# A change to a kernel

A Trainium2 kernel in raw Bass. Each change is traced through the code before it is run; then its result is given, and at the end why.

## The inputs

The reference program's inputs, by name, type and shape:

~~~text
L0_attn_x: float32 [16, 256, 128]
L0_attn_mask: int32 [4, 256]
L0_attn_Wq: float32 [128, 128]
L0_attn_bq: float32 [128]
L0_attn_Wk: float32 [128, 128]
L0_attn_bk: float32 [128]
L0_attn_Wv: float32 [128, 128]
L0_attn_bv: float32 [128]
L0_attn_Wo: float32 [128, 128]
L0_attn_bo: float32 [128]
L0_ffn_w_router: float32 [16, 128]
L0_ffn_gate_up_proj: float32 [16, 128, 512]
L0_ffn_down_proj: float32 [16, 256, 128]
L0_ffn_w_gate: float32 [256, 128]
L0_ffn_w_up: float32 [256, 128]
L0_ffn_w_down: float32 [128, 256]
~~~

## The kernel

This version passes the check below. Parts that the changes do not touch are left out, as marked.

~~~python
from contextlib import ExitStack
import concourse.bass as bass
from concourse import mybir
F32 = mybir.dt.float32
BF16 = mybir.dt.bfloat16
I32 = mybir.dt.int32
U32 = mybir.dt.uint32
ALU = mybir.AluOpType
ACT = mybir.ActivationFunctionType
AX = mybir.AxisListType.X
P = 128
EPS = 1e-5
EPS_DEN = 1e-6
RSQRT_MAGIC = float(0x5F3759DF)
def live(index, count):
    return not isinstance(index, int) or 0 <= index < count
def at_least(eng, sem, count):
    if not isinstance(count, int) or count > 0:
        eng.wait_ge(sem, count)
def run_steps(eng, body, first, lo, hi, last, unroll, ring):
    assert (hi - lo) % unroll == 0 and unroll % ring == 0
    for s in range(first, last):
        body(s, s % ring)
def run_quads(eng, body, first, lo, hi, last):
    assert (hi - lo) % 2 == 0
    for q in range(first, last):
        for k in range(4):
            body(q, k, q % 2)
def tiles(first, count=1):
    return bass.ds(first, count) if not isinstance(first, int) else slice(first, first + count)
def flat(ap):
    return ap.rearrange("p a b -> p (a b)")
class Series:
    def __init__(self, eng, sem, base):
        self.eng, self.sem, self.count = eng, sem, base
    def done(self, ins):
        ins.then_inc(self.sem, 1)
        self.count = self.count + 1
    def wait(self):
        at_least(self.eng, self.sem, self.count)
# ... lines 41 to 46 left out
    yield series.done(fused(out=ve, in0=sq_even, scalar=width * EPS, in1=sq_odd, op0=ALU.add, op1=ALU.add))
    series.wait()
    yield series.done(fused(out=t, in0=t, scalar=0.25, in1=t, op0=ALU.mult, op1=ALU.mult))
    yield series.done(tensor(mean2, mean_even, mean_odd, ALU.add))
    series.wait()
    yield series.done(fused(out=ve, in0=ve, scalar=1.0 / width, in1=t, op0=ALU.mult, op1=ALU.add))
# ... lines 53 to 59 left out
    yield series.done(fused(out=t, in0=t, scalar=-10.0 / 3.0, in1=t, op0=ALU.add, op1=ALU.mult))
    series.wait()
    yield series.done(fused(out=y, in0=t, scalar=5.0, in1=y, op0=ALU.add, op1=ALU.mult))
# ... lines 63 to 65 left out
    yield series.done(fused(out=t, in0=t, scalar=-27.0 / 1024.0, in1=ve, op0=ALU.mult, op1=ALU.mult))
    series.wait()
    yield series.done(fused(out=rs, in0=t, scalar=0.5625, in1=y, op0=ALU.add, op1=ALU.mult))
# ... lines 69 to 74 left out
        yield fused(out=nm, in0=mean2, scalar=-0.5, in1=rs, op0=ALU.mult, op1=ALU.mult)
RSTD_STEPS = 13
ALLOC_STEPS = 17
def finish(steps):
    for ins in steps:
        pass
    return ins
def build(nc, x, w_att, b_qkv, bo, w_ffn, gate_up, down, out):
    B, S, D = out.shape
    NH = 16
    HD = D // NH
    E = w_ffn.shape[1] % D
    F = gate_up.shape[1] // (2 * E)
    FC = F // P
    NTOK = B * S
    NT = NTOK // P
    TPB = S // P
    ST = (NTOK + E * (P - 1)) // P
    GT = 4
    NG = NT // GT
    QUADS = -(-ST // 4)
    GD = GT * D
    KVW = NH * HD * HD
    CW = D + NH
    assert D == P and TPB == 2 and NT % GT == 0
    RW = 2 * D + 4
    SCALE, SHIFT, TOKEN = 2 * D, 2 * D + 1, 2 * D + 2
    x_dram = x.rearrange("p (t d) -> p t d", d=D)
    out_rows = out.rearrange("b s d -> (b s) d")
    sorted_rows = nc.dram_tensor("sorted_rows", (ST * P, RW), F32, kind="Internal").ap()
    sorted_tiles = sorted_rows.rearrange("(j p) d -> p j d", p=P)
    cleared_rows = sorted_rows.rearrange("(p j) d -> p j d", p=P)
    with ExitStack() as ctx:
        def sb(name, shape, dt=F32):
            return ctx.enter_context(nc.sbuf_tensor(name, shape, dt))
        def sem(name):
            return ctx.enter_context(nc.semaphore(name))
        col_index = sb("col_index", [P, P])
        row_index = sb("row_index", [P, 1])
        row_start = sb("row_start", [P, 1])
        ident = sb("ident", [P, P])
        upto = sb("upto", [P, P])
        ones = sb("ones", [P, E])
        before_bf = sb("before_bf", [P, P], BF16)
        ones_bf = sb("ones_bf", [P, P], BF16)
        from_last = sb("from_last", [P, E])
        row_index_less = sb("row_index_less", [P, 1])
        head_start = sb("head_start", [P, CW])
        in_head = sb("in_head", [P, CW])
        head_mask = sb("head_mask", [P, CW])
        wait_taker = sb("wait_taker", [P, 1])
        w_qkvo = sb("w_qkvo", [P, 4 * D])
        w_qkv, w_o = w_qkvo[:, 0:3 * D], w_qkvo[:, 3 * D:4 * D]
        w_all = sb("w_ffn", [P, 2 * F + FC * D + E])
        w_g, w_u = w_all[:, 0:F], w_all[:, F:2 * F]
        w_d = w_all[:, 2 * F:2 * F + FC * D].rearrange("p (c d) -> p c d", d=D)
        w_r = w_all[:, 2 * F + FC * D:2 * F + FC * D + E]
        neg_mean = sb("neg_mean", [P, P])
        mean_row = sb("mean_row", [1, P])
        b_row = sb("b_row", [1, 3 * D])
        w_exp = sb("w_exp", [P, E, 2 * F])
        w_exp_down = sb("w_exp_down", [P, E, FC, D])
        bias = sb("bias", [P, D])
        bias_left = sb("bias_left", [P, D])
        bias_part = sb("bias_part", [P, 3, D], BF16)
        bias_rows = sb("bias_rows", [P, D], BF16)
        rows = sb("rows", [P, ST, RW])
        stats = sb("stats", [P, NT, 6])
        rs1 = sb("rs1", [P, NT])
# ... lines 144 to 170 left out
        hT = sb("hT", [P, FC, GD])
# ... lines 172 to 206 left out
        pair = [ctx.enter_context(nc.psum_tensor(f"banks{2 * i}", [P, 1024], F32)) for i in range(4)]
        bank = [pair[i // 2][:, 512 * (i % 2):512 * (i % 2 + 1)] for i in range(8)]
        CHUNKS = [(0, 4), (4, NT)]
        LOADS = [(0, 4), (4, 16), (16, NT)]
# ... lines 211 to 260 left out
        s_h = sem("shared_h")
        s_sh = sem("shared_down")
        s_sh_out = sem("shared_stored")
        s_logit = sem("logits_ready")
        s_top = sem("top_found")
        s_route = sem("routing_steps")
        s_chosen = sem("expert_chosen")
        s_rank = sem("ranks_counted")
        s_alloc = sem("allocation_steps")
        s_slot = sem("slots_ready")
        s_tanh = sem("half_tanh_ready")
        s_score = sem("score_ready")
        s_scale = sem("scales_ready")
        s_scattered = sem("rows_scattered")
        s_tile_rank = sem("tile_ranks_ready")
        s_tile_row = sem("tile_ranks_turned")
        s_experts = sem("tile_experts_ready")
        s_quad = [sem(f"quad_loaded{i}") for i in range(4)]
        s_loaded = sem("slot_quads_loaded")
        s_xs = sem("xs_ready")
        s_xs_t = sem("xs_transposed")
        s_xsT = sem("xsT_ready")
        s_wn = sem("expert_weights_copied")
        s_gue = sem("expert_gate_up")
        s_silue = sem("expert_silu")
        s_he = sem("expert_h_ready")
        s_de = sem("expert_down")
# ... lines 288 to 294 left out
        CH = 6
        Z_READ, S_READ = [2, 1], [3, 2]
        SN = RSTD_STEPS + 1
        EXTRA, MAINS_FROM = 2, 12
        SQ = RSTD_STEPS + 1
        NORM_STEPS = [4, 3, 2, 1]
        ADDED_BY_POOL = 4 * (QUADS - 2)
        ps_qkv = [bank[0], bank[1]]
        ps_s = [pair[1], pair[2]]
        ps_xT, ps_o = bank[6], bank[7]
        ps_t2, ps_r, ps_y2, ps_rank = bank[6], bank[0], bank[1], bank[7]
        ps_g, ps_u = [bank[2], bank[3]], [bank[4], bank[5]]
        ps_gue, ps_ye, ps_xs = [bank[2], bank[3]], [bank[0], bank[1]], bank[6]
        ps_turn = bank[5]
        block = ctx.enter_context(nc.Block())
        @block.sync
        def _(sp):
            sp.dma_start(w_qkvo[:], w_att).then_inc(s_w, 16)
            for c, (t0, t1) in enumerate(LOADS):
                sp.dma_start(rows[:, t0:t1, 0:D], x_dram[:, t0:t1, :]).then_inc(s_x[c], 16)
            sp.dma_start(w_all[:], w_ffn).then_inc(s_w2, 16)
            sp.wait_ge(s_zero, 1)
            for j in range(0, ST, ST - NT):
                n = min(ST - NT, ST - j)
                sp.dma_start(cleared_rows[:, j:j + n, :], rows[:, NT:NT + n, :]).then_inc(s_cleared, 16)
            for e in range(0, E, 4):
                sp.dma_start(w_exp[:, e:e + 4, :],
                             gate_up[:, e * 2 * F:(e + 4) * 2 * F].rearrange("h (e f) -> h e f", f=2 * F)
                             ).then_inc(s_wexp, 16)
                sp.dma_start(w_exp_down[:, e:e + 4, :, :],
                             down[:, e * FC * D:(e + 4) * FC * D].rearrange("f (e c h) -> f e c h", c=FC, h=D)
                             ).then_inc(s_wexp, 16)
            sp.wait_ge(s_scattered, 16 * NT)
            quads = [(q, min(q + 4, ST)) for q in range(0, ST, 4)]
            for n, (j0, j1) in enumerate(quads):
                if n >= 4:
                    sp.wait_ge(s_quad[n % 4], 16 * (n // 4))
                    sp.sem_inc(s_loaded, 1)
                sp.dma_start(rows[:, j0:j1, :], sorted_tiles[:, j0:j1, :]).then_inc(s_quad[n % 4], 16)
            for n in range(len(quads), len(quads) + 4):
                sp.wait_ge(s_quad[n % 4], 16 * (n // 4))
                sp.sem_inc(s_loaded, 1)
        @block.gpsimd
        def _(pool):
            whole = dict(allow_small_or_imprecise_dtypes=True)
            nc.gpsimd.iota(col_index[:], [[1, P]], 0, 0, **whole).then_inc(s_iota, 1)
            nc.gpsimd.iota(row_index[:], [[0, 1]], 0, 1, **whole).then_inc(s_iota, 1)
            nc.gpsimd.iota(row_index_less[:], [[0, 1]], 1 - HD, 1, **whole)
            nc.gpsimd.iota(head_start[:, 0:D].rearrange("p (h d) -> p h d", h=NH), [[HD, NH], [0, HD]], 0, 0, **whole)
            nc.gpsimd.iota(head_start[:, D:CW], [[HD, NH]], 0, 0, **whole).then_inc(s_iota, 1)
            nc.gpsimd.iota(row_start[:], [[0, 1]], 0, P, **whole).then_inc(s_iota, 1)
            nc.gpsimd.memset(bias_rows[:], 0.0).then_inc(s_bias_clear, 1)
            nc.gpsimd.memset(rows[:, NT:ST, :], 0.0).then_inc(s_zero, 1)
            nc.gpsimd.iota(rows[:, 0:NT, TOKEN], [[-P, NT]], NTOK, -1, **whole)
            nc.gpsimd.memset(rows[:, 0:NT, TOKEN + 1], 0.0)
            def step1(t, u):
                pool.wait_ge(s_elu, 2 * (t + 1))
                at_least(pool, s_att, t - 3)
                nc.gpsimd.tensor_tensor(qk[:, u, :], ex[:, u % 2, :], rl[:, u % 2, :], ALU.add).then_inc(s_qk, 1)
                pool.wait_ge(s_qk, t + 1)
                pool.wait_ge(s_v, t + 1)
                at_least(pool, s_s, t - 2)
                k = qk[:, u, D:2 * D].rearrange("p (h o d) -> p h o d", h=NH, o=1).to_broadcast([P, NH, HD, HD])
                v = vv[:, u % 2, 0:D].rearrange("p (h m o) -> p h m o", h=NH, o=1).to_broadcast([P, NH, HD, HD])
                nc.gpsimd.tensor_tensor(kv[:, u, :].rearrange("p (h m d) -> p h m d", h=NH, m=HD),
                                        k, v, ALU.mult).then_inc(s_kv, 1)
            run_steps(pool, step1, 0, 4, 28, NT, 8, 4)
            for g in range(NG):
                u = g % 2
                own = slice(GT * g, GT * (g + 1))
                pool.wait_ge(s_tanh, g + 1)
                nc.gpsimd.tensor_scalar(score[:, u, :], half_tanh[:], 0.5, 0.5,
                                        ALU.mult, ALU.add).then_inc(s_score, 1)
                pool.wait_ge(s_score, g + 1)
                pos = slice(GT * (g + 1), GT * (g + 2))
                nc.gpsimd.tensor_tensor(rows[:, own, SCALE], rstd2[:, 0, pos], score[:, u, :],
                                        ALU.mult).then_inc(s_scale, 1)
                nc.gpsimd.tensor_tensor(rows[:, own, SHIFT], nmean2[:, 0, pos], score[:, u, :],
                                        ALU.mult).then_inc(s_scale, 1)
                pool.wait_ge(s_scale, 2 * g + 2)
                pool.wait_ge(s_sh_out, g + 1)
                pool.wait_ge(s_slot, g + 1)
                if g == 0:
                    pool.wait_ge(s_cleared, 16 * len(range(0, ST, ST - NT)))
                for t in range(GT * g, GT * (g + 1)):
                    nc.gpsimd.indirect_dma_start(
                        out=sorted_rows, out_offset=bass.IndirectOffsetOnAxis(ap=slot_i[:, t:t + 1], axis=0),
                        in_=rows[:, t, :], in_offset=None).then_inc(s_scattered, 16)
            for j in range(ST + 1):
                if j < ADDED_BY_POOL:
                    r = flat(rows[:, j:j + 1, 0:D])
                    pool.wait_ge(s_yn, j + 1)
                    nc.gpsimd.tensor_tensor(r, r, yn[:, j % 4, :], ALU.add).then_inc(s_fin, 1)
                if j > 0:
                    if j <= ADDED_BY_POOL:
                        pool.wait_ge(s_fin, j)
                    else:
                        pool.wait_ge(s_fin_last, j - ADDED_BY_POOL)
                    nc.gpsimd.indirect_dma_start(
                        out=out_rows, out_offset=bass.IndirectOffsetOnAxis(ap=token_i[:, j - 1:j], axis=0),
                        in_=rows[:, j - 1, 0:D], in_offset=None,
                        bounds_check=NTOK - 1, oob_is_err=False).then_inc(s_out, 16)
            pool.wait_ge(s_out, 16 * ST)
        @block.scalar
        def _(act):
            act.dma_start(b_row[:], b_qkv).then_inc(s_b, 16)
            act.dma_start(bias[:], bo.rearrange("(o d) -> o d", o=1).to_broadcast([P, D])).then_inc(s_bias, 16)
            def bias_row(n):
                if n:
                    act.wait_ge(s_bias_left, n)
                nc.scalar.copy(bias_part[:, n, :], (bias_left if n else bias)[:]).then_inc(s_bias_part, 1)
                act.wait_ge(s_bias_part, n + 1)
                row = slice(32 * n, 32 * n + 1)
                nc.scalar.copy(bias_rows[row, :], bias_part[row, n, :]).then_inc(s_bias_rows, 1)
            act.wait_ge(s_bias, 16)
            act.wait_ge(s_bias_clear, 1)
            bias_row(0)
            def step1(t, u):
                if live(t + 4, NT):
                    at = t + 4
                    act.wait_ge(s_norm1, len(CHUNKS) if not isinstance(t, int) else
                                1 + max(c for c, (t0, _) in enumerate(CHUNKS) if t0 <= at))
                    at_least(act, s_xn_t, t + 3)
                    nc.scalar.activation(xn[:, u % 2, :], flat(rows[:, tiles(at), 0:D]), ACT.Identity,
                                         bias=nm1[:, tiles(at)], scale=rs1[:, tiles(at)]).then_inc(s_xn, 1)
                if live(t + 3, NT):
                    act.wait_ge(s_xn_t, t + 4)
                    at_least(act, s_qkv, t + 2)
                    if u % 2 and live(t, NT):
                        act.wait_ge(s_q_t, t + 1)
                    nc.scalar.copy(xnT[:, (u + 3) % 2, :], ps_xT[:, 0:D]).then_inc(s_xnT, 1)
                if t in (-2, 0):
                    bias_row(1 if t else 2)
                if u % 2 and live(t, NT):
                    act.wait_ge(s_q_t, t + 1)
                    at_least(act, s_carried, t - 1)
                    nc.scalar.copy(qT[:], ps_xT[:, D:2 * D]).then_inc(s_qT, 2)
                if live(t - 2, NT):
                    act.wait_ge(s_att_t, t - 1)
                    at_least(act, s_y, t - 2)
                    nc.scalar.copy(attT[:], ps_o[:, 0:D]).then_inc(s_attT, 1)
                if live(t + 2, NT):
                    act.wait_ge(s_qkv, t + 3)
                    at_least(act, s_qk, t + 1)
                    nc.scalar.activation(neg[:, u % 2, :], ps_qkv[u % 2][:, 0:2 * D], ACT.Relu, scale=-1.0).then_inc(s_neg, 1)
                    nc.scalar.activation(rl[:, u % 2, :], ps_qkv[u % 2][:, 0:2 * D], ACT.Relu).then_inc(s_elu, 1)
                    act.wait_ge(s_neg, t + 3)
                    nc.scalar.activation(ex[:, u % 2, :], neg[:, u % 2, :], ACT.Exp, scale=-1.0).then_inc(s_elu, 1)
                    at_least(act, s_kv, t + 1)
                    nc.scalar.copy(vv[:, u % 2, 0:D], ps_qkv[u % 2][:, 2 * D:3 * D]).then_inc(s_v, 1)
                if live(t - 2, NT):
                    act.wait_ge(s_y, t - 1)
                    nc.scalar.copy(flat(rows[:, tiles(t - 2), D:2 * D]), ps_o[:, D:2 * D]).then_inc(s_y_out, 1)
            def step2(s, u):
                if live(s, NG):
                    for f in range(FC):
                        act.wait_ge(s_gu, 2 * s + 1 + f)
                        at_least(act, s_h, 2 * s - 1 + f)
                        nc.scalar.activation(silu_g[:, f, :], ps_g[f][:], ACT.Silu).then_inc(s_silu, 1)
                if live(s + 1, NG):
                    act.wait_ge(s_xm_t, s + 2)
                    at_least(act, s_logit, s)
                    nc.scalar.copy(xmT[:, (u + 1) % 2, :], ps_t2[:]).then_inc(s_xmT, 1)
                if live(s + 3, NG):
                    act.wait_ge(s_norm2, s + 4)
                    for k in range(GT):
                        c = tiles(GT * (s + 3) + k)
                        ins = nc.scalar.activation(
                            ya[:, (u + 1) % 2, k * D:(k + 1) * D], flat(rows[:, c, D:2 * D]),
                            ACT.Identity, bias=nmean2[:, 1, c], scale=rstd2[:, 1, c])
                        if k % 2:
                            ins.then_inc(s_ya, 1)
                if live(s + 2, NG):
                    act.wait_ge(s_norm2, s + 4)
                    at_least(act, s_xm_t, s + 1)
                    for k in range(GT):
                        c = tiles(GT * (s + 3) + k)
                        ins = nc.scalar.activation(
                            xm[:, u % 2, k * D:(k + 1) * D], flat(rows[:, tiles(GT * (s + 2) + k), 0:D]),
                            ACT.Identity, bias=nmean2[:, 0, c], scale=rstd2[:, 0, c])
                    ins.then_inc(s_xm, 1)
                if live(s, NG):
                    act.wait_ge(s_top, s + 1)
                    at_least(act, s_score, s)
                    nc.scalar.activation(half_tanh[:], top[:, u, :], ACT.Tanh, scale=0.5).then_inc(s_tanh, 1)
                    act.wait_ge(s_sh, s + 1)
                    nc.scalar.copy(rows[:, tiles(GT * s, GT), D:2 * D],
                                   ps_y2[:].rearrange("p (t d) -> p t d", d=D)).then_inc(s_sh_out, 1)
            run_steps(act, step1, -4, 4, 28, NT - 2, 8, 4)
            step2(-3, 1)
            step1(NT - 2, 2)
            step1(NT - 1, 3)
            step2(-2, 0)
            step1(NT, 0)
            step1(NT + 1, 1)
            run_steps(act, step2, -1, 1, 5, NG, 2, 2)
            act.wait_ge(s_experts, 1)
            act.wait_ge(s_wexp, 16 * (E // 4) * 2)
            def step3(q, u, parity):
                j = 4 * q + u
                if live(j + 4, ST):
                    e = act.value_load(tile_expert[0:1, tiles(j + 4)], min_val=0, max_val=E - 1)
                    if u == 0:
                        act.wait_ge(s_loaded, q + 2)
                    at_least(act, s_xs_t, j + 3)
                    r = rows[:, tiles(j + 4), :]
                    nc.scalar.activation(xs[:, u % 2, :], flat(r[:, :, 0:D]), ACT.Identity,
                                         bias=flat(r[:, :, SHIFT:SHIFT + 1]),
                                         scale=flat(r[:, :, SCALE:SCALE + 1])).then_inc(s_xs, 1)
                if live(j + 3, ST):
                    act.wait_ge(s_xs_t, j + 4)
                    at_least(act, s_gue, j + 2)
                    nc.scalar.copy(xsT[:, (u + 1) % 2, :], ps_xs[:, 0:D]).then_inc(s_xsT, 1)
                if live(j + 2, ST):
                    act.wait_ge(s_gue, j + 3)
                    at_least(act, s_he, j + 1)
                    nc.scalar.activation(silu_e[:, u % 2, :], ps_gue[u % 2][:, 0:F], ACT.Silu).then_inc(s_silue, 1)
                if live(j + 4, ST):
                    nc.scalar.copy(w_now[:, u % 2, :], flat(w_exp[:, bass.ds(e, 1), :])).then_inc(s_wn, 1)
            run_quads(act, step3, -1, 1, 9, 12)
        @block.vector
        def _(dve):
            setup = Series(dve, s_setup, 0)
            dve.wait_ge(s_iota, 2)
            nc.vector.tensor_scalar(ident[:], col_index[:], row_index[:], None, ALU.is_equal).then_inc(s_const, 1)
            nc.vector.memset(mean_row[:], 1.0 / D)
            nc.vector.memset(neg_mean[:], -1.0 / D).then_inc(s_mean, 1)
            def stats_of(t0, t1):
                for t in range(t0, t1):
                    yield nc.vector.bn_stats(stats[:, t, :], rows[:, t, 0:D])
            def norm_chunk(c, series):
                r = slice(*CHUNKS[c])
                return rstd_steps(nc, series, [stats[:, r, n] for n in range(6)], D,
                                  [scratch1[:, n, r] for n in range(4)], rs1[:, r], nm1[:, r], raised=True)
# ... lines 529 to 549 left out
            def left_of_bias(n):
                dve.wait_ge(s_bias_part, n + 1)
                if n:
                    dve.wait_ge(s_bias_left, n)
                nc.vector.tensor_tensor(bias_left[:], (bias_left if n else bias)[:], bias_part[:, n, :],
                                        ALU.subtract).then_inc(s_bias_left, 1)
# ... lines 556 to 570 left out
            def step1(t, u, others=iter(()), between=3):
                def other(count=between):
                    for _ in range(count):
                        next(others, None)
                multiplied = S_READ[u % 2]
                if live(t, NT):
                    dve.wait_ge(s_z, t + 1)
                    nc.vector.tensor_tensor(zq[:], ps_qkv[u % 2][:, 3 * D:4 * D], qk[:, u, 0:D],
                                            ALU.mult).then_inc(s_chain, 1)
                    other()
                if u % 2 == 0 and live(t, NT):
                    nc.vector.tensor_tensor(carry[:], ps_qkv[0][:, 0:CW], head_mask[:], ALU.mult).then_inc(s_chain, 1)
                    other()
                if live(t - 1, NT):
                    dve.wait_ge(s_chain, CH * (t - 1) + S_READ[1 - u % 2] + 3)
                    nc.vector.reciprocal(rden[:], rden[:]).then_inc(s_recip, 1)
                    other()
                if live(t, NT):
                    dve.wait_ge(s_s, t + 1)
                    nc.vector.tensor_tensor(
                        prod[:].rearrange("p (h m d) -> p h m d", h=NH, m=HD),
                        ps_s[u % 2][:].rearrange("p (h m d) -> p h m d", h=NH, m=HD),
                        qk[:, u, 0:D].rearrange("p (h o d) -> p h o d", h=NH, o=1).to_broadcast([P, NH, HD, HD]),
                        ALU.mult).then_inc(s_chain, 1)
                    other()
                if live(t - 1, NT):
                    dve.wait_ge(s_recip, t)
                    dve.wait_ge(s_chain, CH * t)
                    at_least(dve, s_att_t, t - 2)
                    nc.vector.tensor_tensor(att[:, 1 - u % 2, :].rearrange("p (h m) -> p h m", h=NH),
                                            num[:].rearrange("p (h m) -> p h m", h=NH),
                                            rden[:].rearrange("p (h o) -> p h o", o=1).to_broadcast([P, NH, HD]),
                                            ALU.mult).then_inc(s_att, 1)
                    other()
                if live(t, NT):
                    dve.wait_ge(s_chain, CH * t + Z_READ[u % 2])
                    nc.vector.tensor_reduce(den[:], zq[:].rearrange("p (h d) -> p h d", h=NH), AX,
                                            ALU.add).then_inc(s_chain, 1)
                    other()
                    dve.wait_ge(s_chain, CH * t + multiplied)
                    at_least(dve, s_att, t)
                    nc.vector.tensor_reduce(num[:], prod[:].rearrange("p (n d) -> p n d", d=HD), AX,
                                            ALU.add).then_inc(s_chain, 1)
                    other()
                    dve.wait_ge(s_chain, CH * t + multiplied + 1)
                    if u % 2 == 0:
                        nc.vector.tensor_scalar(rden[:], den[:], EPS_DEN, None, ALU.add).then_inc(s_chain, 1)
                        other()
                    else:
                        dve.wait_ge(s_carried, t + 1)
                        nc.vector.scalar_tensor_tensor(out=rden[:], in0=den[:], scalar=EPS_DEN,
                                                       in1=ps_xT[:, 3 * D:2 * D + CW],
                                                       op0=ALU.add, op1=ALU.add).then_inc(s_chain, 1)
                        other()
                        dve.wait_ge(s_chain, CH * t + multiplied + 2)
                        nc.vector.tensor_tensor(num[:], num[:], ps_xT[:, 2 * D:3 * D], ALU.add).then_inc(s_chain, 1)
                        other()
                other(99)
            def slot_steps(g, u):
# ... lines 630 to 633 left out
                def wide(ap):
                    return ap.rearrange("p (o e) -> p o e", o=1).to_broadcast([P, GT, E])
# ... lines 636 to 650 left out
                sr.wait()
                ends = flat(all_ends[:, tiles(g + 1), :])
                yield sr.done(scalar(ends, given[:], flat(all_ends[:, tiles(g), E - 1:E]), None, ALU.add))
                sr.wait()
                yield sr.done(tensor(shift_new[:], ends, room[:, now, :], ALU.subtract))
# ... lines 656 to 664 left out
                sr.wait()
                yield sr.done(tensor(slot_of[:], slot_of[:], chosen[:, now, :, :], ALU.mult))
                sr.wait()
                yield sr.done(nc.vector.tensor_reduce(slot[:], slot_of[:], AX, ALU.add))
                sr.wait()
                yield nc.vector.tensor_copy(slot_i[:, tiles(GT * g, GT)], slot[:]).then_inc(s_slot, 1)
            def h_and_choice_steps(s, u):
                logits = ps_r[:, 0:GT * E].rearrange("p (k e) -> p k e", e=E)
                def h(f):
                    dve.wait_ge(s_silu, 2 * s + 1 + f)
                    at_least(dve, s_sh, s)
                    return nc.vector.tensor_tensor(hT[:, f, :], silu_g[:, f, :], ps_u[f][:], ALU.mult).then_inc(s_h, 1)
                final = isinstance(s, int) and s == NG - 1
                if not final:
                    yield h(0)
                dve.wait_ge(s_logit, s + 1)
                yield nc.vector.tensor_reduce(top[:, u, :], logits, AX, ALU.max).then_inc(s_top, 1)
                if not final:
                    yield h(1)
                dve.wait_ge(s_top, s + 1)
                yield nc.vector.tensor_tensor(
                    is_top[:], logits, top[:, u, :].rearrange("p (k o) -> p k o", o=1).to_broadcast([P, GT, E]),
                    ALU.is_equal).then_inc(s_route, 1)
                dve.wait_ge(s_route, 3 * s + 1)
                yield nc.vector.tensor_tensor(
                    is_top[:], is_top[:], from_last[:].rearrange("p (o e) -> p o e", o=1).to_broadcast([P, GT, E]),
                    ALU.mult).then_inc(s_route, 1)
                dve.wait_ge(s_route, 3 * s + 2)
                yield nc.vector.tensor_reduce(first_top[:], is_top[:], AX, ALU.max).then_inc(s_route, 1)
                dve.wait_ge(s_route, 3 * s + 3)
                yield nc.vector.tensor_tensor(
                    chosen[:, u, :, :], is_top[:],
                    first_top[:].rearrange("p (k o) -> p k o", o=1).to_broadcast([P, GT, E]),
                    ALU.is_equal).then_inc(s_chosen, 1)
                if final:
                    yield h(0)
                    yield h(1)
            def prepare_steps(s, u):
                norm = Series(dve, s_series2, SN * (s + 3))
                if isinstance(s, int) and s <= 0:
                    dve.wait_ge(s_y_out, NT if s == 0 else GT * (s + 4))
                if live(s + 3, NG):
                    for k in range(GT):
                        ins = nc.vector.bn_stats(stats2[:, 1, k, :], flat(rows[:, tiles(GT * (s + 3) + k), D:2 * D]))
                        if k < GT - 1 or live(s + 2, NG):
                            yield ins
                if live(s + 2, NG):
                    for half in range(2):
                        dve.wait_ge(s_ya, 2 * (s + 2) + 1 + half)
                        xg = rows[:, tiles(GT * (s + 2) + 2 * half, 2), 0:D]
                        yield nc.vector.tensor_tensor(
                            xg, xg, ya[:, u % 2, 2 * half * D:2 * (half + 1) * D].rearrange("p (t d) -> p t d", d=D),
                            ALU.add).then_inc(s_x1, 1)
                    dve.wait_ge(s_x1, 2 * (s + 3))
                    nc.vector.memset(wait_taker[:], 0.0)
                    for k in range(GT):
                        ins = nc.vector.bn_stats(stats2[:, 0, k, :], flat(rows[:, tiles(GT * (s + 2) + k), 0:D]))
                        if k < GT - 1:
                            yield ins
                kinds = slice(0 if live(s + 2, NG) else 1, 2 if live(s + 3, NG) else 1)
                if kinds.start < kinds.stop:
                    norm.done(ins)
                    yield ins
                    c = tiles(GT * (s + 3), GT)
                    steps = rstd_steps(nc, norm, [stats2[:, kinds, :, n] for n in range(6)], D,
                                       [scratch2[:, n, kinds, :] for n in range(4)],
                                       rstd2[:, kinds, c], nmean2[:, kinds, c])
                    for n, ins in enumerate(steps):
                        if n == RSTD_STEPS:
                            ins.then_inc(s_norm2, 1)
                        yield ins
            def step2(s, u):
                slots = slot_steps(s - 1, 1 - u) if live(s - 1, NG) else iter(())
                mains = h_and_choice_steps(s, u) if live(s, NG) else iter(())
                for n, ins in enumerate(prepare_steps(s, u)):
                    for _ in range(EXTRA if n == GT - 1 else 1):
                        next(slots, None)
                    if n >= MAINS_FROM and (n - MAINS_FROM) % 2 == 0:
                        next(mains, None)
                for ins in slots:
                    pass
                for ins in mains:
                    pass
            run_steps(dve, step1, 0, 4, 28, 28, 8, 4)
            step1(NT - 4, 0, prepare_steps(-3, 1))
            step1(NT - 3, 1)
            step1(NT - 2, 2, prepare_steps(-2, 0))
            step1(NT - 1, 3)
            step1(NT, 0)
            run_steps(dve, step2, -1, 1, 5, NG + 1, 2, 2)
            dve.wait_ge(s_slot, NG)
            dve.wait_ge(s_iota, 4)
            setup.done(nc.vector.tensor_scalar(flat(passed[:]), flat(all_ends[:, 1:, :]), row_start[:], None, ALU.is_le))
            setup.wait()
            nc.vector.tensor_reduce(tile_rank[:], flat(passed[:]), AX, ALU.add).then_inc(s_tile_rank, 1)
            dve.wait_ge(s_tile_row, 1)
            setup.done(nc.vector.tensor_copy(tile_expert[:], ps_turn[0:1, 0:P]))
            setup.wait()
            nc.vector.tensor_scalar(tile_expert[:], tile_expert[:], E - 1, None, ALU.bitwise_and).then_inc(s_experts, 1)
            norms3 = {}
            def step3(q, u, parity):
                j = 4 * q + u
                def norm_step(count=1):
                    for _ in range(count):
                        next(norms3["steps"], None)
                if u == 0 and live(q - 1, QUADS):
                    n = min(4, ST - 4 * (q - 1)) if isinstance(q, int) else 4
                    norm = Series(dve, s_series3, SQ * (q - 1))
                    norms3["n"] = n
                    norms3["steps"] = norm_quad(q, n, norm, 1 - parity)
                elif u == 0:
                    norms3["steps"] = iter(())
                if live(j - 8, ST):
                    i = tiles(j - 8)
                    if u == 0:
                        dve.wait_ge(s_series3, SQ * (q - 1))
                    if live(j - 12, ST):
                        dve.wait_ge(s_fin, min(j - 11, ADDED_BY_POOL) if isinstance(j, int) else j - 11)
                    nc.vector.tensor_scalar(yn[:, u, :], flat(rows[:, i, D:2 * D]), rstd3[:, parity, u:u + 1],
                                            nmean3[:, parity, u:u + 1], ALU.mult, ALU.add).then_inc(s_yn, 1)
                if u:
                    norm_step()
                at_least(dve, s_sum, min(j, ST) if isinstance(j, int) else j)
                if live(j + 2, ST):
                    dve.wait_ge(s_silue, j + 3)
                    at_least(dve, s_de, j + 1)
                    nc.vector.tensor_tensor(hT_e[:, u % 2, :], silu_e[:, u % 2, :], ps_gue[u % 2][:, F:2 * F],
                                            ALU.mult).then_inc(s_he, 1)
                if u:
                    norm_step()
                if live(j - 1, ST):
                    nc.vector.bn_stats(stats3[:, (u + 3) % 4, :],
                                       flat(rows[:, tiles(j - 1), D:2 * D])).then_inc(s_stats3, 1)
                norm_step()
                if live(j - 8, ST) and isinstance(j, int) and j - 8 >= ADDED_BY_POOL:
                    dve.wait_ge(s_yn, j - 7)
                    nc.vector.tensor_tensor(flat(rows[:, i, 0:D]), flat(rows[:, i, 0:D]), yn[:, u, :],
                                            ALU.add).then_inc(s_fin_last, 1)
                if live(j, ST):
                    r = flat(rows[:, tiles(j), D:2 * D])
                    dve.wait_ge(s_de, j + 1)
                    nc.vector.tensor_tensor(r, ps_ye[u % 2][:, 0:D], r, ALU.add).then_inc(s_sum, 1)
                norm_step(NORM_STEPS[u])
                if u == 3:
                    norm_step(20)
            def norm_quad(q, n, norm, parity):
                dve.wait_ge(s_stats3, min(4 * q, ST) if isinstance(q, int) else 4 * q)
                for ins in rstd_steps(nc, norm, [stats3[:, 0:n, k] for k in range(6)], D,
                                      [scratch3[:, k, 0:n] for k in range(4)], rstd3[:, parity, 0:n],
                                      nmean3[:, parity, 0:n]):
                    last = ins
                    yield ins
                norm.done(last)
                c = tiles(4 * (q - 1), n)
                yield nc.vector.tensor_scalar(token_i[:, c], rows[:, c, TOKEN], -1.0, float(NTOK),
                                              ALU.mult, ALU.add)
            run_quads(dve, step3, -1, 3, 11, QUADS + 2)
        @block.tensor
        def _(pe):
            def step1(t, u):
                odd = u % 2
                if live(t, NT):
                    pe.wait_ge(s_qk, t + 1)
                    pe.wait_ge(s_v, t + 1)
                    if isinstance(t, int) and t == 0:
                        pe.wait_ge(s_const, 4)
                    ins = nc.tensor.matmul(ps_qkv[u % 2][:, 3 * D:4 * D], upto[:], qk[:, u, D:2 * D],
                                           start=True, stop=True)
                    if not odd:
                        ins = nc.tensor.matmul(ps_qkv[0][:, 0:CW], qk[:, u, D:2 * D], vv[:, 0, :],
                                               start=True, stop=True)
                    ins.then_inc(s_z, 1)
                    pe.wait_ge(s_kv, t + 1)
                    at_least(pe, s_chain, CH * (t - 2) + S_READ[odd])
                    for half in range(2):
                        cols = slice(half * 512, (half + 1) * 512)
                        ins = nc.tensor.matmul(ps_s[u % 2][:, cols], upto[:], kv[:, u, cols], start=True, stop=True)
                    ins.then_inc(s_s, 1)
                if not odd and live(t - 1, NT):
                    pe.wait_ge(s_chain, CH * t)
                if live(t + 3, NT):
                    pe.wait_ge(s_xn, t + 4)
                    at_least(pe, s_xnT, t + 3)
                    nc.tensor.transpose(ps_xT[:, 0:D], xn[:, (u + 3) % 2, :], ident[:]).then_inc(s_xn_t, 1)
                if odd and live(t, NT):
                    nc.tensor.transpose(ps_xT[:, D:2 * D], qk[:, u, 0:D], ident[:]).then_inc(s_q_t, 2)
                if live(t - 2, NT):
                    pe.wait_ge(s_att, t - 1)
                    at_least(pe, s_y_out, t - 2)
                    nc.tensor.transpose(ps_o[:, 0:D], att[:, u % 2, :], ident[:]).then_inc(s_att_t, 1)
                if live(t + 2, NT):
                    pe.wait_ge(s_xnT, t + 3)
                    if isinstance(t, int) and t == -2:
                        pe.wait_ge(s_folded, 1)
                    at_least(pe, s_chain, CH * t + Z_READ[odd])
                    nc.tensor.matmul(ps_qkv[u % 2][:, 0:3 * D], xnT[:, u % 2, :], w_qkv,
                                     start=True, stop=True).then_inc(s_qkv, 1)
                if live(t - 2, NT):
                    pe.wait_ge(s_attT, t - 1)
                    if t == 2:
                        pe.wait_ge(s_const, 2)
                        pe.wait_ge(s_bias_rows, 3)
                    nc.tensor.matmul(ps_o[:, D:2 * D], ones_bf[:], bias_rows[:],
                                     start=True, stop=False)
                    nc.tensor.matmul(ps_o[:, D:2 * D], attT[:], w_o, start=False, stop=True).then_inc(s_y, 1)
                if odd and live(t, NT):
                    pe.wait_ge(s_qT, t + 1)
                    pe.wait_ge(s_chain, CH * (t - 1) + Z_READ[0])
                    nc.tensor.matmul(ps_xT[:, 2 * D:2 * D + CW], qT[:], carry[:], start=True, stop=True
                                     ).then_inc(s_carried, 2)
# ... lines 875 to 877 left out
            pe.wait_ge(s_w, 16)
            nc.tensor.matmul(ps_s[0][:, 0:3 * D], neg_mean[:], w_qkv, start=False, stop=True).then_inc(s_fold, 1)
            pe.wait_ge(s_const, 1)
            run_steps(pe, step1, -3, 4, 28, NT + 2, 8, 4)
            def step2(s, u):
                def gate_up_of(f):
                    if live(s, NG):
                        at_least(pe, s_h, 2 * s - 1 + f)
                        nc.tensor.matmul(ps_g[f][:], w_g[:, f * P:(f + 1) * P], xmT[:, u % 2, :],
                                         start=True, stop=True)
                        nc.tensor.matmul(ps_u[f][:], w_u[:, f * P:(f + 1) * P], xmT[:, u % 2, :],
                                         start=True, stop=True).then_inc(s_gu, 1)
                if live(s, NG):
                    pe.wait_ge(s_xmT, s + 1)
                gate_up_of(0)
                if live(s, NG):
                    at_least(pe, s_chosen, s)
                    for k in range(GT):
                        ins = nc.tensor.matmul(ps_r[:, k * E:(k + 1) * E], xmT[:, u % 2, k * P:(k + 1) * P],
                                               w_r, start=True, stop=True)
                    ins.then_inc(s_logit, 1)
                gate_up_of(1)
                if live(s + 1, NG):
                    pe.wait_ge(s_xm, s + 2)
                    at_least(pe, s_xmT, s + 1)
                    for k in range(GT):
                        ins = nc.tensor.transpose(ps_t2[:, k * P:(k + 1) * P],
                                                  xm[:, (u + 1) % 2, k * D:(k + 1) * D], ident[:])
                    ins.then_inc(s_xm_t, 1)
                def rank():
                    n = GT * E
                    pick = chosen[:, u, :, :].rearrange("p k e -> p (k e)")
                    pe.wait_ge(s_chosen, s + 1)
                    nc.tensor.matmul(ps_rank[:, 0:n], before_bf[:], pick, start=True, stop=False)
                    for k in range(1, GT):
                        nc.tensor.matmul(ps_rank[:, k * E:n], ones_bf[:], pick[:, 0:n - k * E],
                                         start=False, stop=k == GT - 1)
                    for k in range(GT):
                        ins = nc.tensor.matmul(ps_rank[:, n:n + E], ones_bf[:], pick[:, k * E:(k + 1) * E],
                                               start=k == 0, stop=k == GT - 1)
                    ins.then_inc(s_rank, 1)
                if isinstance(s, int) and s == NG - 1:
                    rank()
                if live(s, NG):
                    pe.wait_ge(s_h, 2 * s + 2)
                    at_least(pe, s_sh_out, s)
                    for k in range(GT):
                        for f in range(FC):
                            ins = nc.tensor.matmul(ps_y2[:, k * D:(k + 1) * D], hT[:, f, k * P:(k + 1) * P],
                                                   w_d[:, f, :], start=f == 0, stop=f == FC - 1)
                    ins.then_inc(s_sh, 1)
                if live(s, NG) and not (isinstance(s, int) and s == NG - 1):
                    rank()
            pe.wait_ge(s_w2, 16)
            pe.wait_ge(s_const, 7)
            pe.wait_ge(s_xnT, NT)
            pe.wait_ge(s_chain, CH * NT)
            step2(-1, 1)
            pe.wait_ge(s_chain, CH * NT)
            pe.wait_ge(s_y_out, NT)
            run_steps(pe, step2, 0, 1, 7, NG, 2, 2)
            pe.wait_ge(s_tile_rank, 1)
            nc.tensor.matmul(ps_turn[0:1, 0:P], tile_rank[:], ident[:], start=True, stop=True).then_inc(s_tile_row, 1)
            def step3(q, u, parity):
                j = 4 * q + u
                if live(j, ST):
                    e = pe.value_load(tile_expert[0:1, tiles(j)], min_val=0, max_val=E - 1)
                if live(j + 3, ST):
                    pe.wait_ge(s_xs, j + 4)
                    at_least(pe, s_xsT, j + 3)
                    nc.tensor.transpose(ps_xs[:, 0:D], xs[:, (u + 1) % 2, :], ident[:]).then_inc(s_xs_t, 1)
                if live(j + 2, ST):
                    pe.wait_ge(s_xsT, j + 3)
                    pe.wait_ge(s_wn, j + 3)
                    at_least(pe, s_he, j + 1)
                    for c in range(2 * FC):
                        ins = nc.tensor.matmul(ps_gue[u % 2][:, c * P:(c + 1) * P],
                                               w_now[:, u % 2, c * P:(c + 1) * P], xsT[:, u % 2, :],
                                               start=True, stop=True)
                    ins.then_inc(s_gue, 1)
                if live(j, ST):
                    pe.wait_ge(s_he, j + 1)
                    at_least(pe, s_sum, j - 1)
                    for c in range(FC):
                        ins = nc.tensor.matmul(ps_ye[u % 2][:, 0:D], hT_e[:, u % 2, c * P:(c + 1) * P],
                                               flat(w_exp_down[:, bass.ds(e, 1), c, :]),
                                               start=c == 0, stop=c == FC - 1)
                    ins.then_inc(s_de, 1)
            pe.wait_ge(s_experts, 1)
            pe.wait_ge(s_wexp, 16 * (E // 4) * 2)
            run_quads(pe, step3, -1, 1, 9, QUADS)
_INS = ["x", "w_att", "b_qkv", "bo", "w_ffn", "gate_up", "down"]
def kernel(**inputs):
# ... lines 971 to 975 left out
    D = x_shape[-1]
    def by_row(w):
        return np.swapaxes(w.reshape(-1, P, w.shape[-1]), 0, 1).reshape(P, -1)
# ... lines 979 to 991 left out
    for name in _INS:
        a = np.ascontiguousarray(laid[name])
        arrays[f"in_{name}"] = a
        args.append(nc.dram_tensor(f"in_{name}", a.shape, mybir.dt.from_np(a.dtype), kind="ExternalInput").ap())
    out = nc.dram_tensor("out_0", x_shape, F32, kind="ExternalOutput").ap()
# ... lines 997 to 1000 left out
~~~

## The check

Each version is built for the chip and then run in the instruction-level simulator with its race detector on. The run must end, and the outputs must be finite and agree with the reference within bounds. A version can fail by a data race, a semaphore race, a deadlock, NaN or inf, wrong values, a read of memory that it has not written, or a refusal by the build. The simulator fills memory that was never written with NaN and refuses most reads of bytes that still belong to an earlier tile.

## Change 1, to the kernel above

~~~diff
--- before.py
+++ after.py
@@ -128,6 +128,7 @@
         w_all = sb("w_ffn", [P, 2 * F + FC * D + E])
         w_g, w_u = w_all[:, 0:F], w_all[:, F:2 * F]
         w_d = w_all[:, 2 * F:2 * F + FC * D].rearrange("p (c d) -> p c d", d=D)
+        w_g_u = w_all[:, 0:2 * F]
         w_r = w_all[:, 2 * F + FC * D:2 * F + FC * D + E]
         neg_mean = sb("neg_mean", [P, P])
         mean_row = sb("mean_row", [1, P])
@@ -272,6 +273,7 @@
         s_score = sem("score_ready")
         s_scale = sem("scales_ready")
         s_scattered = sem("rows_scattered")
+        s_last_scatters = sem("last_scatters_begun")
         s_tile_rank = sem("tile_ranks_ready")
         s_tile_row = sem("tile_ranks_turned")
         s_experts = sem("tile_experts_ready")
@@ -304,8 +306,9 @@
         ps_xT, ps_o = bank[6], bank[7]
         ps_t2, ps_r, ps_y2, ps_rank = bank[6], bank[0], bank[1], bank[7]
         ps_g, ps_u = [bank[2], bank[3]], [bank[4], bank[5]]
+        ps_last = [ps_y2, ps_t2]
         ps_gue, ps_ye, ps_xs = [bank[2], bank[3]], [bank[0], bank[1]], bank[6]
-        ps_turn = bank[5]
+        ps_turn, ps_idle = bank[5], bank[4]
         block = ctx.enter_context(nc.Block())
         @block.sync
         def _(sp):
@@ -325,13 +328,13 @@
                              down[:, e * FC * D:(e + 4) * FC * D].rearrange("f (e c h) -> f e c h", c=FC, h=D)
                              ).then_inc(s_wexp, 16)
             sp.wait_ge(s_scattered, 16 * NT)
-            quads = [(q, min(q + 4, ST)) for q in range(0, ST, 4)]
-            for n, (j0, j1) in enumerate(quads):
+            pieces = [(0, 1), (1, 4)] + [(q, min(q + 4, ST)) for q in range(4, ST, 4)]
+            for n, (j0, j1) in enumerate(pieces):
                 if n >= 4:
                     sp.wait_ge(s_quad[n % 4], 16 * (n // 4))
                     sp.sem_inc(s_loaded, 1)
                 sp.dma_start(rows[:, j0:j1, :], sorted_tiles[:, j0:j1, :]).then_inc(s_quad[n % 4], 16)
-            for n in range(len(quads), len(quads) + 4):
+            for n in range(len(pieces), len(pieces) + 4):
                 sp.wait_ge(s_quad[n % 4], 16 * (n // 4))
                 sp.sem_inc(s_loaded, 1)
         @block.gpsimd
@@ -377,9 +380,13 @@
                 if g == 0:
                     pool.wait_ge(s_cleared, 16 * len(range(0, ST, ST - NT)))
                 for t in range(GT * g, GT * (g + 1)):
+                    if g == NG - 1:
+                        pool.wait_ge(s_sh_out, g + 1 + (t - GT * g) // 2)
                     nc.gpsimd.indirect_dma_start(
                         out=sorted_rows, out_offset=bass.IndirectOffsetOnAxis(ap=slot_i[:, t:t + 1], axis=0),
                         in_=rows[:, t, :], in_offset=None).then_inc(s_scattered, 16)
+                    if g == NG - 1:
+                        pool.sem_inc(s_last_scatters, 1)
             for j in range(ST + 1):
                 if j < ADDED_BY_POOL:
                     r = flat(rows[:, j:j + 1, 0:D])
@@ -478,8 +485,15 @@
                     at_least(act, s_score, s)
                     nc.scalar.activation(half_tanh[:], top[:, u, :], ACT.Tanh, scale=0.5).then_inc(s_tanh, 1)
                     act.wait_ge(s_sh, s + 1)
-                    nc.scalar.copy(rows[:, tiles(GT * s, GT), D:2 * D],
-                                   ps_y2[:].rearrange("p (t d) -> p t d", d=D)).then_inc(s_sh_out, 1)
+                    if s < NG - 1:
+                        nc.scalar.copy(rows[:, tiles(GT * s, GT), D:2 * D],
+                                       ps_y2[:].rearrange("p (t d) -> p t d", d=D)).then_inc(s_sh_out, 1)
+                    else:
+                        for half in range(2):
+                            act.wait_ge(s_sh, s + 1 + half)
+                            nc.scalar.copy(rows[:, tiles(GT * s + 2 * half, 2), D:2 * D],
+                                           ps_last[half][:, 0:2 * D].rearrange("p (t d) -> p t d", d=D)
+                                           ).then_inc(s_sh_out, 1)
             run_steps(act, step1, -4, 4, 28, NT - 2, 8, 4)
             step2(-3, 1)
             step1(NT - 2, 2)
@@ -487,7 +501,8 @@
             step2(-2, 0)
             step1(NT, 0)
             step1(NT + 1, 1)
-            run_steps(act, step2, -1, 1, 5, NG, 2, 2)
+            for g in range(-1, NG):
+                step2(g, g % 2)
             act.wait_ge(s_experts, 1)
             act.wait_ge(s_wexp, 16 * (E // 4) * 2)
             def step3(q, u, parity):
@@ -495,7 +510,9 @@
                 if live(j + 4, ST):
                     e = act.value_load(tile_expert[0:1, tiles(j + 4)], min_val=0, max_val=E - 1)
                     if u == 0:
-                        act.wait_ge(s_loaded, q + 2)
+                        act.wait_ge(s_loaded, q + 3 if q >= 0 else 1)
+                    elif j == -3:
+                        act.wait_ge(s_loaded, 2)
                     at_least(act, s_xs_t, j + 3)
                     r = rows[:, tiles(j + 4), :]
                     nc.scalar.activation(xs[:, u % 2, :], flat(r[:, :, 0:D]), ACT.Identity,
@@ -674,12 +691,11 @@
                     dve.wait_ge(s_silu, 2 * s + 1 + f)
                     at_least(dve, s_sh, s)
                     return nc.vector.tensor_tensor(hT[:, f, :], silu_g[:, f, :], ps_u[f][:], ALU.mult).then_inc(s_h, 1)
-                final = isinstance(s, int) and s == NG - 1
-                if not final:
-                    yield h(0)
+                routed_first = s >= NG - 2
+                yield h(0)
                 dve.wait_ge(s_logit, s + 1)
                 yield nc.vector.tensor_reduce(top[:, u, :], logits, AX, ALU.max).then_inc(s_top, 1)
-                if not final:
+                if not routed_first:
                     yield h(1)
                 dve.wait_ge(s_top, s + 1)
                 yield nc.vector.tensor_tensor(
@@ -696,8 +712,7 @@
                     chosen[:, u, :, :], is_top[:],
                     first_top[:].rearrange("p (k o) -> p k o", o=1).to_broadcast([P, GT, E]),
                     ALU.is_equal).then_inc(s_chosen, 1)
-                if final:
-                    yield h(0)
+                if routed_first:
                     yield h(1)
             def prepare_steps(s, u):
                 norm = Series(dve, s_series2, SN * (s + 3))
@@ -751,7 +766,8 @@
             step1(NT - 2, 2, prepare_steps(-2, 0))
             step1(NT - 1, 3)
             step1(NT, 0)
-            run_steps(dve, step2, -1, 1, 5, NG + 1, 2, 2)
+            for g in range(-1, NG + 1):
+                step2(g, g % 2)
             dve.wait_ge(s_slot, NG)
             dve.wait_ge(s_iota, 4)
             setup.done(nc.vector.tensor_scalar(flat(passed[:]), flat(all_ends[:, 1:, :]), row_start[:], None, ALU.is_le))
@@ -916,17 +932,22 @@
                         ins = nc.tensor.matmul(ps_rank[:, n:n + E], ones_bf[:], pick[:, k * E:(k + 1) * E],
                                                start=k == 0, stop=k == GT - 1)
                     ins.then_inc(s_rank, 1)
-                if isinstance(s, int) and s == NG - 1:
+                if s >= NG - 2:
                     rank()
                 if live(s, NG):
                     pe.wait_ge(s_h, 2 * s + 2)
                     at_least(pe, s_sh_out, s)
                     for k in range(GT):
                         for f in range(FC):
-                            ins = nc.tensor.matmul(ps_y2[:, k * D:(k + 1) * D], hT[:, f, k * P:(k + 1) * P],
-                                                   w_d[:, f, :], start=f == 0, stop=f == FC - 1)
-                    ins.then_inc(s_sh, 1)
-                if live(s, NG) and not (isinstance(s, int) and s == NG - 1):
+                            if s < NG - 1:
+                                into = ps_y2[:, k * D:(k + 1) * D]
+                            else:
+                                into = ps_last[k // 2][:, (k % 2) * D:(k % 2 + 1) * D]
+                            ins = nc.tensor.matmul(into, hT[:, f, k * P:(k + 1) * P], w_d[:, f, :],
+                                                   start=f == 0, stop=f == FC - 1)
+                        if k == GT - 1 or (s == NG - 1 and k == 1):
+                            ins.then_inc(s_sh, 1)
+                if live(s, NG) and s < NG - 2:
                     rank()
             pe.wait_ge(s_w2, 16)
             pe.wait_ge(s_const, 7)
@@ -935,9 +956,17 @@
             step2(-1, 1)
             pe.wait_ge(s_chain, CH * NT)
             pe.wait_ge(s_y_out, NT)
-            run_steps(pe, step2, 0, 1, 7, NG, 2, 2)
+            for g in range(NG):
+                step2(g, g % 2)
             pe.wait_ge(s_tile_rank, 1)
             nc.tensor.matmul(ps_turn[0:1, 0:P], tile_rank[:], ident[:], start=True, stop=True).then_inc(s_tile_row, 1)
+            for n in range(GT + 2):
+                if 0 < n <= GT:
+                    pe.wait_ge(s_last_scatters, n)
+                elif n > GT:
+                    pe.wait_ge(s_scattered, 16 * NT)
+                for _ in range(1 if 0 < n <= GT else 2):
+                    nc.tensor.matmul(ps_idle[:], ident[:], w_g_u[:, 0:4 * P], start=True, stop=True)
             def step3(q, u, parity):
                 j = 4 * q + u
                 if live(j, ST):
~~~

### Trace

1. The hunks, in order.
 - `w_g_u = w_all[:, 0:2 * F]` is a view of loaded weights, with no new bytes.
 - `s_last_scatters` is one new semaphore.
 - `ps_last = [ps_y2, ps_t2]` is banks 1 and 6, and `ps_idle` is bank 4.
 - SP: `pieces` splits the first quad into (0,1) and (1,4), touching `s_quad` and `s_loaded`.
 - Pool: the last group's scatters wait on `s_sh_out` in halves, each followed by `sem_inc(s_last_scatters, 1)`.
 - ACT: the last group's copy is in two halves from banks 1 and 6, `run_steps` becomes a plain loop, and the `s_loaded` thresholds change.
 - DVE: `h(0)` always comes first; `h(1)` comes after the choice for s >= NG-2; plain loop.
 - PE: `rank()` moves ahead of the down product for s >= NG-2, the last down product spans two banks with two increments of `s_sh`, plain loop, and eight idle matmuls are added.

2. Sizes. `run_steps(pe, step1, -3, 4, 28, NT + 2, 8, 4)` and the other loop bounds fit NT = 32, so NG = 8. `run_quads(act, step3, -1, 1, 9, 12)` fits QUADS = 12, taken as E = 16 and ST = (4096 + 16·127)//128 = 47. Two gate banks give FC = 2 and F = 256. `run_steps` as printed is already `for s in range(first, last): body(s, s % ring)`, so `for g in range(-1, NG): step2(g, g % 2)` issues the same calls (-1 % 2 = 1). Comparisons such as `s < NG - 1` see plain integers.

3. SP loads. `pieces` has 2 + 11 = 13 entries, n = 0..12, the last being (44,47). At n = 4 SP waits `s_quad[0]` >= 16 (piece 0) and sets `s_loaded` to 1. At n = 8 it waits 32 on the same semaphore (pieces 0 and 4). The tail is n = 13..16: n = 13 waits `s_quad[1]` >= 48 (pieces 1, 5, 9), and n = 16 waits `s_quad[0]` >= 64 (pieces 0, 4, 8, 12). Final `s_loaded` is 13. Each semaphore has one DMA in flight, because SP waits before issuing its next. This meets the Trainium skill's DMA page, which warns that two DMAs sharing a semaphore can satisfy a wait early.

4. Does ACT wait for the right piece? At j = -4 it reads tile 0 (piece 0) with wait 1. At j = -3 it reads tile 1 (piece 1); u is 1, so `elif j == -3` is reached, with wait 2. Tiles 2 and 3 belong to the same piece. At q = 0, u = 0, tile 4 is piece 2, with wait q + 3 = 3. At q = 5, tile 24 is piece 7, with wait 8. At q = 10, tile 44 is piece 12, with wait 13, the last value reached. At q = 11, `live(48, 47)` is false. The counts close exactly.

5. `s_sh` and `s_sh_out`. PE gives `s_sh` one increment for each of s = 0..6 (7), then at s = 7 after k = 1 (8) and k = 3 (9). ACT waits 8, then 8 + half: 8 and 9. DVE's `at_least(dve, s_sh, s)` goes up to 7 only. ACT raises `s_sh_out` to 7 by s = 6, then to 8 and 9. Pool at g = 7 waits 8 for t = 28, 29 and 8 + 1 = 9 for t = 30, 31. ACT writes rows 28:30 and 30:32 separately, so a scatter of row 28 does not read bytes still being written.

6. Is bank 6 free for the last down product? Its earlier contents are the transposes for group 7, issued by PE at s = 6 and copied by ACT at s = 6 with `s_xmT` reaching 8. PE at s = 7 begins with `pe.wait_ge(s_xmT, s + 1)`, i.e. 8. Bank 1 is covered by `at_least(pe, s_sh_out, s)` = 7. While ACT copies bank 1, PE writes bank 6, so there is no collision. Within bank 6, k = 2 finishes its f = 0, 1 pair before k = 3 starts. The Trainium skill's PSUM page says a starting matmul clears the bank's bits and leaves the data, so k = 2's sums survive.

7. Next users of bank 6. `ps_xs` is bank 6, and step3's first transpose writes it after `s_xs` >= 1. That activation waited for `s_loaded` >= 1, which follows `s_scattered` = 16·32, which needs t = 31's scatter, which needed `s_sh_out` = 9. The second half copy is therefore complete. PE also waits `s_scattered` itself in the idle loop. Bank 1 as `ps_ye[1]` follows by the same chain.

8. Early `rank()` at s = 6: could it overwrite bank 7 while group 5's slot steps still read it? The old place was after the down product. In DVE `step2(6)`, `prepare_steps(6)` yields nothing: `live(9, 8)` and `live(8, 8)` are false and kinds is slice(1, 1). The loop `for ins in slots: pass` therefore runs all of `slot_steps(5)` before any main. The `s_chosen` = 7 increment comes from a later main, and `rank()` waits `s_chosen` >= 7. ScalarE and VectorE queues are strict FIFO per the skill, so the `s_chosen` increment, on a later VectorE compute instruction, covers the reads. Parts of `slot_steps` are left out, so where bank 7 is read is not visible. At s = 7 the same order held already.

9. Does the new order of h and choice deadlock? At s = 6 PE does gate 0, logits, gate 1, the transposes for group 7, rank (needs `s_chosen` 7), then the down product (`s_h` 14). DVE does h(0), top, choice, chosen, h(1). h(1) needs `s_silu` 14; ACT's second silu needs `s_gu` 14, issued before rank. Nothing in the choice needs the down product. ACT's later wait `s_sh` 7 comes after both silus and the xmT copy.
 At s = 7 DVE first runs `slot_steps(6)`, whose ranks PE issued at s = 6. h(0) waits `s_silu` 15 and `s_sh` 7. ACT's silu 0 needs `s_gu` 15 and `s_h` 13, both reachable. Silu 1 needs `s_gu` 16, and PE's gate 1 needs `s_h` 14 from s = 6. Then top, choice, rank (`s_chosen` 8), h(1), `s_h` 16, down product. No cycle exists.

10. Buffer reuse under that order. h(0) at s = 7 overwrites `hT[:, 0]`; `s_sh` >= 7 shows group 6's product finished reading it. h(1) at s = 6 is still the second increment (14), so `2 * s - 1 + f` keeps its meaning: `s_h` 13 frees gate 0, 14 frees gate 1. Group 7 used to issue both h last; the counts are 15 and 16 either way.

11. Idle matmuls. `w_g_u[:, 0:4 * P]` is 512 columns of loaded weights (`s_w2` 16 waited by PE), `ident` is [128,128], and the output is 512 fp32, one whole bank. Bank 4 was `ps_u[0]`; its last reader is h(0) at s = 7, and PE passed `s_h` >= 16. Step3 uses banks 0 to 3 and 6, so nothing reads bank 4 later. DVE may read `ps_turn` meanwhile, but that is bank 5. The zero region is only bank 4.

12. Idle waits. Pool raises `s_last_scatters` to 4 and PE waits 1, 2, 3, 4; then `s_scattered` = 512, the full total. Pool's last scatters need `s_slot` 8, from `slot_steps(7)` after rank(7), which PE issued before the idle loop. DVE's `s_tile_row` comes from the matmul ahead of that loop. Neither path needs an idle matmul. `sem_inc` marks issue only, but no data hangs on it.

13. Weighing. No fault was found. The riskiest new access is the down product into bank 6, closed by `pe.wait_ge(s_xmT, s + 1)` before it and by the chain `s_sh_out` 9, `s_scattered`, `s_loaded`, `s_xs` after it. Remaining doubt is the left-out part of `slot_steps` against the earlier `rank()`. The forecast is a pass.

Verdict before the run: it passes the check (chance of passing: 90 in 100).

### Result

The version passed the check. It also gave the right result on a Trainium2 chip.

## Why change 1 passed

A near version failed with a data race:

~~~text
PsumBankConflict: PSUM bank conflict (core 0): Activation READ(banks0) and the earlier PE WRITE(banks0) both use PSUM bank 1, partitions 0-31, and nothing orders them: the earlier instruction is PE instruction #530 and engine Activation is only synchronized with PE instructions through #524.
Prior Instruction I-6036 :  PE Matmult out=[dt.float32@banks0_set+896:[[1024, 128], [1, 128]]] in=[dt.float32@w_ffn_set+640:[[784, 128], [1, 128]], dt.float32@hT_set+896:[[1024, 128], [1, 128]]] start_tensor_calc=False stop_tensor_calc=True tile_size=(128, 128) tile_position=(0, 0)  update:S[shared_down]++1
[cut]
~~~

From that version to this one (the hunks that bear on the fault; 3 others are left out):

~~~diff
--- before.py
+++ after.py
@@ -306,4 +307,5 @@
         ps_t2, ps_r, ps_y2, ps_rank = bank[6], bank[0], bank[1], bank[7]
         ps_g, ps_u = [bank[2], bank[3]], [bank[4], bank[5]]
+        ps_last = [ps_y2, ps_t2]
         ps_gue, ps_ye, ps_xs = [bank[2], bank[3]], [bank[0], bank[1]], bank[6]
         ps_turn, ps_idle = bank[5], bank[4]
@@ -486,7 +490,8 @@
                                        ps_y2[:].rearrange("p (t d) -> p t d", d=D)).then_inc(s_sh_out, 1)
                     else:
-                        for k in range(GT):
-                            act.wait_ge(s_sh, s + 1 + k)
-                            nc.scalar.copy(flat(rows[:, tiles(GT * s + k), D:2 * D]), ps_y2[:, k * D:(k + 1) * D]
+                        for half in range(2):
+                            act.wait_ge(s_sh, s + 1 + half)
+                            nc.scalar.copy(rows[:, tiles(GT * s + 2 * half, 2), D:2 * D],
+                                           ps_last[half][:, 0:2 * D].rearrange("p (t d) -> p t d", d=D)
                                            ).then_inc(s_sh_out, 1)
             run_steps(act, step1, -4, 4, 28, NT - 2, 8, 4)
@@ -935,7 +940,11 @@
                     for k in range(GT):
                         for f in range(FC):
-                            ins = nc.tensor.matmul(ps_y2[:, k * D:(k + 1) * D], hT[:, f, k * P:(k + 1) * P],
-                                                   w_d[:, f, :], start=f == 0, stop=f == FC - 1)
-                        if k == GT - 1 or s == NG - 1:
+                            if s < NG - 1:
+                                into = ps_y2[:, k * D:(k + 1) * D]
+                            else:
+                                into = ps_last[k // 2][:, (k % 2) * D:(k % 2 + 1) * D]
+                            ins = nc.tensor.matmul(into, hT[:, f, k * P:(k + 1) * P], w_d[:, f, :],
+                                                   start=f == 0, stop=f == FC - 1)
+                        if k == GT - 1 or (s == NG - 1 and k == 1):
                             ins.then_inc(s_sh, 1)
                 if live(s, NG) and s < NG - 2:
~~~

The delicate place is the last group's down product, which ACT now evacuates in pieces while PE is still writing. The rule is on the Trainium skill's PSUM page: two engines must not access one bank and 32-partition quadrant at once, even at disjoint columns. `ps_last = [ps_y2, ps_t2]` obeys it. k = 0, 1 go to bank 1 and raise `s_sh` to 8; k = 2, 3 go to bank 6 and raise it to 9. ACT reads bank 1 after 8, while PE writes only bank 6, and reads bank 6 only after 9. Bank 6 is free because PE has waited for `s_xmT` 8.

The near version kept all four products in `ps_y2`, with an increment and an ACT copy per k. In its message the write at `banks0_set+896` is bank 1, column 384, with `hT_set+896` and `w_ffn_set+640`: k = 3, f = 1, the last product. ACT was synchronized only through #524. Counting two matmuls per k back from #530, #524 ends k = 0, so the read is likely the first copy, made after `s_sh` reached 8. The columns were disjoint but the bank was shared. The passing version puts half of the products in another bank.

The trace in hindsight. The forecast was right. Step 6 decided it, with "While ACT copies bank 1, PE writes bank 6, so there is no collision"; step 5's counts, 8 then 9, support it. The recounts agree: 13 pieces, final `s_loaded` 13, `s_sh` 9, eight idle matmuls. Step 8 rested partly on left-out lines of `slot_steps`; the pass settles that doubt for this check. Three of step 2's inferred sizes are borne out by the message: a row of 784 = 512 + 256 + 16 fits F = 256, FC = 2 and E = 16.

To carry over. When a PSUM evacuation is split so that it overlaps later matmuls, check that each piece being read lies in a different bank from the products still being written; disjoint columns with a semaphore per piece are not enough.
